# A change to a kernel

A Trainium2 kernel in Tile. Each change is traced through the code before it is run; then its result is given, and at the end why.

## The inputs

From the reference program:

~~~python
kernel_name = 'mk_prb_d1_jaxref_r8_c9dc63'
_drawn_inputs = setup_inputs
def setup_inputs(seed: int=0):
    np.random.seed(seed)
    _w = jnp.asarray
    def _L0_attn_setup():
        import jax, jax.numpy as jnp
        import numpy as np
        HEADS = 16
        SCALE = 8.0
        EPS = 1e-12
        def _l2norm(t):
            n = jnp.sqrt(jnp.sum(t * t, axis=-1, keepdims=True))
            return t / jnp.maximum(n, EPS)
        key = jax.random.key(seed)
        k0, k1, k2, k3, k4 = jax.random.split(key, 5)
        b, n, d = (1, 512, 128)
        w_scale = 1.0 / np.sqrt(d)
        return {'x': jax.random.normal(k0, (b, n, d), dtype=jnp.float32), 'Wq': jax.random.normal(k1, (d, d), dtype=jnp.float32) * w_scale, 'Wk': jax.random.normal(k2, (d, d), dtype=jnp.float32) * w_scale, 'Wv': jax.random.normal(k3, (d, d), dtype=jnp.float32) * w_scale, 'Wo': jax.random.normal(k4, (d, d), dtype=jnp.float32) * w_scale}
    _L0_attn_in = _L0_attn_setup()
    def _L0_ffn_setup():
        import jax, jax.numpy as jnp
        import numpy as np
        B, S, H, M, E, K = (4, 256, 128, 512, 8, 2)
        key = jax.random.key(seed)
        ks = jax.random.split(key, 6)
        x = jax.random.normal(ks[0], (B, S, H), dtype=jnp.float32)
        Wr = jax.random.normal(ks[1], (E, H), dtype=jnp.float32) * (1.0 / np.sqrt(H))
        W1 = jax.random.normal(ks[2], (E, M, H), dtype=jnp.float32) * np.sqrt(2.0 / (H + M))
        b1 = jax.random.normal(ks[3], (E, M), dtype=jnp.float32) * 1e-06
        W2 = jax.random.normal(ks[4], (E, H, M), dtype=jnp.float32) * np.sqrt(2.0 / (H + M))
        b2 = jax.random.normal(ks[5], (E, H), dtype=jnp.float32) * 1e-06
        return {'x': x, 'Wr': Wr, 'W1': W1, 'b1': b1, 'W2': W2, 'b2': b2}
    _L0_ffn_in = _L0_ffn_setup()
    _d = {'L0_attn_x': _L0_attn_in['x'], 'L0_attn_Wq': _L0_attn_in['Wq'], 'L0_attn_Wk': _L0_attn_in['Wk'], 'L0_attn_Wv': _L0_attn_in['Wv'], 'L0_attn_Wo': _L0_attn_in['Wo'], 'L0_ffn_Wr': _L0_ffn_in['Wr'], 'L0_ffn_W1': _L0_ffn_in['W1'], 'L0_ffn_b1': _L0_ffn_in['b1'], 'L0_ffn_W2': _L0_ffn_in['W2'], 'L0_ffn_b2': _L0_ffn_in['b2']}
    _x0 = _d['L0_attn_x']
    _d['L0_attn_x'] = jax.random.normal(jax.random.fold_in(jax.random.key(seed), 1), (16, 512, 128), dtype=_x0.dtype)
    del _x0
    return _d
def setup_inputs(seed=0):
    import zlib
    import numpy as np
    out = dict(_drawn_inputs(seed))
    spreads = {}
    factors = {}
    for name, (base, spread) in spreads.items():
        noise = np.random.default_rng([zlib.crc32(name.encode()), seed]).standard_normal(out[name].shape)
        drawn = base * np.exp(spread * noise) if base else spread * noise
        out[name] = jnp.asarray(drawn.astype(out[name].dtype))
    for name, factor in factors.items():
        out[name] = (out[name] * factor).astype(out[name].dtype)
    return out
~~~

## The kernel

This version passes the check below.

~~~python
from contextlib import ExitStack
import concourse.bass as bass
import concourse.tile as tile
from concourse import mybir
from concourse.bass import ts
from concourse.masks import make_identity
from concourse._compat import with_exitstack
F32 = mybir.dt.float32
I32 = mybir.dt.int32
AF = mybir.ActivationFunctionType
ALU = mybir.AluOpType
AX = mybir.AxisListType
PSUM = bass.MemoryType.PSUM
HEADS = 16
SCALE = 8.0
L2_EPS = 1e-12
LN_EPS = 1e-5
@with_exitstack
def attention_moe_kernel(
    ctx: ExitStack,
    tc: tile.TileContext,
    x: bass.AP,
    wq: bass.AP,
    wk: bass.AP,
    wv: bass.AP,
    wo: bass.AP,
    wrT: bass.AP,
    w1T: bass.AP,
    b1T: bass.AP,
    w2T: bass.AP,
    b2: bass.AP,
    out: bass.AP,
):
    nc = tc.nc
    B, S, D = x.shape
    E = wrT.shape[1]
    M = w1T.shape[2]
    P = 128
    NC = S // P
    NM = M // P
    DH = D // HEADS
    VW = 32
    NQKV = 3 * D
    NG = 4
    GB = 4
    LAG = 2
    NS = 3
    PER = NG * NS
    T = B * S
    NT = B * NC
    BT = 2 * P
    NB = 2 * T // BT + E - 1
    NR = 3
    NFILL = -(-NB * BT // (P * NR))
    SLOTS = NFILL * P * NR
    ROW = D + 2
    FIRST = B - 3
    const = ctx.enter_context(tc.tile_pool(name="const", bufs=1))
    keep = ctx.enter_context(tc.tile_pool(name="keep", bufs=1))
    x_sb = []
    def load_x(b):
        t = keep.tile([P, NC, D], F32, tag=f"x{b}", name=f"x{b}")
        nc.sync.dma_start(t, x[b].rearrange("(c p) d -> p c d", p=P))
        x_sb.append(t)
    wall = const.tile([P, NQKV], F32, name="wall")
    wr_sb = const.tile([P, 32], F32, name="wr_sb")
    wo_sb = const.tile([P, D], F32, name="wo_sb")
    b1_sb = const.tile([P, E, NM], F32, name="b1_sb")
    nc.vector.memset(wr_sb, 0.0)
    nc.scalar.dma_start(wr_sb[:, :E], wrT)
    for n, w in enumerate((wq, wk, wv)):
        nc.scalar.dma_start(wall[:, n * D : (n + 1) * D], w)
    nc.scalar.dma_start(wo_sb, wo)
    nc.scalar.dma_start(b1_sb, b1T)
    for b in range(B):
        load_x(b)
    dram = ctx.enter_context(
        tc.tile_pool(name="dram", bufs=1, space=bass.MemoryType.DRAM)
    )
    slots = dram.tile([SLOTS, ROW], F32, name="slots")
    results = dram.tile([2 * T, D], F32, name="results")
    ident = const.tile([P, P], F32, name="ident")
    make_identity(nc, ident)
    hm4 = const.tile([P, NG, P // (NG * DH)], F32, name="hm4")
    nc.gpsimd.memset(hm4, 1.0)
    for sign, base in ((1, 0), (-1, DH - 1)):
        nc.gpsimd.affine_select(
            out=hm4,
            in_=hm4,
            compare_op=ALU.is_ge,
            fill=0.0,
            base=base,
            pattern=[[-sign * DH, NG], [-sign * NG * DH, P // (NG * DH)]],
            channel_multiplier=sign,
        )
    hmask = const.tile([P, NG], F32, name="hmask")
    nc.vector.tensor_reduce(hmask, hm4, AX.X, ALU.add)
    causal = const.tile([P, P], F32, name="causal")
    nc.gpsimd.memset(causal, 1.0)
    nc.gpsimd.affine_select(
        out=causal, in_=causal, compare_op=ALU.is_ge, fill=0.0, base=0,
        pattern=[[1, P]], channel_multiplier=-1,
    )
    tri = const.tile([P, E, E], F32, name="tri")
    nc.gpsimd.memset(tri, 1.0)
    nc.gpsimd.affine_select(
        out=tri,
        in_=tri,
        compare_op=ALU.is_gt,
        fill=0.0,
        base=0,
        pattern=[[1, E], [-1, E]],
        channel_multiplier=0,
    )
    xnT2 = [
        keep.tile([P, 2, S], F32, tag=f"xnT{b}", name=f"xnT{b}") for b in range(0, B, 2)
    ]
    xnT = [xnT2[b // 2][:, b % 2] for b in range(B)]
    wsel = keep.tile([P, 2, NT], F32, name="wsel")
    pos = keep.tile([P, 2, NT], I32, name="pos")
    bexp = keep.tile([P, NB], F32, name="bexp")
    bexp_i = keep.tile([P, NB], I32, name="bexp_i")
    bias1 = keep.tile([P, NB, NM], F32, name="bias1")
    pool = lambda name, bufs, **kw: ctx.enter_context(
        tc.tile_pool(name=name, bufs=bufs, **kw)
    )
    p1 = pool("p1", 1)
    p2 = pool("p2", 2)
    sm = pool("sm", 2)
    exp_p = pool("exp_p", 6)
    ps_sim = pool("ps_sim", 3, space=PSUM)
    ps_av = pool("ps_av", 1, space=PSUM)
    ps_m = pool("ps_m", 1, space=PSUM)
    def misc(name):
        return ps_m.tile([P, 512], F32, tag="misc", name=name)
    vaugs = [
        p1.tile([P, NC, HEADS, VW], F32, tag=f"vaug{n}", name=f"vaug{n}") for n in range(2)
    ]
    rctx = ExitStack()
    rs = rctx.enter_context(tc.tile_pool(name="rs", bufs=1))
    rows = [
        rs.tile([P, NC, ROW], F32, tag=f"rows{b}", name=f"rows{b}") for b in range(B)
    ]
    sels = [rs.tile([P, NT, E], F32, tag=f"sel{k}", name=f"sel{k}") for k in range(2)]
    st = rs.tile([P, NT, 6], F32, name="st")
    rstd = rs.tile([P, NT], F32, name="rstd")
    shift = rs.tile([P, NT], F32, name="shift")
    ones = rs.tile([P, P], F32, name="ones")
    upper = rs.tile([P, P], F32, name="upper")
    count_up = rs.tile([P, NB], I32, name="count_up")
    iota_b = rs.tile([P, NB], F32, name="iota_b")
    steps_bt = rs.tile([P, T // BT], F32, name="steps_bt")
    back_e = rs.tile([P, E], F32, name="back_e")
    def scratch(name, n):
        return rs.tile([P, NB * E], F32, tag="scratch", name=name, bufs=2)[:, :n]
    def stats(b):
        for c in range(NC):
            nc.vector.bn_stats(st[:, b * NC + c], x_sb[b][:, c])
    def scales(b0, b1):
        cols = slice(b0 * NC, b1 * NC)
        n = (b1 - b0) * NC
        dif = sm.tile([P, n], F32, tag="dif", name=f"dif{b0}")
        var = sm.tile([P, n], F32, tag="var", name=f"var{b0}")
        even, odd = st[:, cols, 1], st[:, cols, 4]
        nc.vector.tensor_sub(dif, even, odd)
        nc.vector.tensor_mul(var, dif, dif)
        nc.vector.scalar_tensor_tensor(
            var, var, D / 4.0, st[:, cols, 2], ALU.mult, ALU.add
        )
        nc.vector.tensor_add(var, var, st[:, cols, 5])
        nc.vector.tensor_scalar(var, var, 1.0 / D, LN_EPS, ALU.mult, ALU.add)
        nc.scalar.activation(var, var, AF.Sqrt)
        nc.vector.reciprocal(rstd[:, cols], var)
        nc.vector.tensor_add(dif, even, odd)
        nc.vector.scalar_tensor_tensor(
            shift[:, cols], dif, -0.5, rstd[:, cols], ALU.mult, ALU.mult
        )
    def normalise(b):
        half = ps_sim.tile([P, 2, S], F32, tag="sim", name=f"xnt{b}")
        for n in range(2):
            for c in range(NC):
                i = (b + n) * NC + c
                nc.scalar.activation(
                    rows[b + n][:, c, :D], x_sb[b + n][:, c], AF.Identity,
                    bias=shift[:, i : i + 1], scale=rstd[:, i : i + 1],
                )
            for c in range(NC):
                nc.tensor.transpose(half[:, n, ts(c, P)], rows[b + n][:, c, :D], ident)
            if n or not b:
                to = xnT2[b // 2] if b else xnT[n]
                (nc.vector.tensor_copy if b % 4 else nc.scalar.copy)(
                    to, half if b else half[:, n]
                )
    logit = {}
    def logits(b0):
        lt = misc(f"lt{b0}")
        for g in range(GB):
            nc.tensor.matmul(
                lt[32 * g : 32 * g + 32], wr_sb, xnT[b0 + g], start=True, stop=True
            )
        ltT = scratch(f"ltT{b0}", S)
        nc.vector.tensor_copy(ltT, lt)
        pt = misc(f"lg{b0}")
        for c in range(NC):
            nc.tensor.transpose(pt[:, ts(c, P)], ltT[:, ts(c, P)], ident)
        lg = logit[b0] = rs.tile([P, GB * NC, E], F32, tag="lg", name=f"lg{b0}", bufs=4)
        nc.vector.tensor_copy(
            lg.rearrange("p (g c) e -> p c g e", g=GB),
            pt.rearrange("p (c g w) -> p c g w", g=GB, w=32)[:, :, :, :E],
        )
    def route(b0):
        n = GB * NC
        cols = slice(b0 * NC, b0 * NC + n)
        three = [P, n, E]
        wide = lambda t: t.unsqueeze(2).to_broadcast(three)
        def new(name, shape=three):
            return rs.tile(shape, F32, tag=name, name=f"{name}{b0}")
        have = {}
        def first():
            have["tops"] = []
            pick(0, logit[b0])
        def pick(k, seen):
            lg, val = logit[b0], new("val")
            mx, at = new(f"mx{k}", [P, n]), new("at", [P, n])
            sel = sels[k][:, cols]
            nc.vector.tensor_reduce(mx, seen, AX.X, ALU.max)
            nc.vector.tensor_tensor(val, seen, wide(mx), ALU.is_equal)
            nc.vector.tensor_mul(val, val, back_e.unsqueeze(1).to_broadcast(three))
            nc.vector.tensor_reduce(at, val, AX.X, ALU.max)
            nc.vector.tensor_tensor(sel, val, wide(at), ALU.is_equal)
            have["tops"].append(mx)
            if not k:
                for g in range(GB):
                    nc.vector.tensor_scalar(
                        rows[b0 + g][:, :, D + 1], at[:, g * NC : (g + 1) * NC],
                        -1.0, float(E), ALU.mult, ALU.add,
                    )
        def second():
            rest = new("rest")
            nc.vector.scalar_tensor_tensor(
                rest, sels[0][:, cols], -3.0e38, logit[b0], ALU.mult, ALU.add
            )
            pick(1, rest)
        def weights():
            tops = have["tops"]
            pr, two = new("pr"), new("two", [P, 2, n])
            nc.vector.tensor_sub(pr, logit[b0], wide(tops[0]))
            nc.scalar.activation(pr, pr, AF.Exp)
            for k in range(2):
                nc.vector.tensor_sub(two[:, k], tops[k], tops[0])
            nc.scalar.activation(two, two, AF.Exp)
            have.update(pr=pr, two=two)
        def shares():
            pr, two = have["pr"], have["two"]
            sums = new("sums", [P, n])
            each = sums.unsqueeze(1).to_broadcast([P, 2, n])
            nc.vector.tensor_reduce(sums, pr, AX.X, ALU.add)
            nc.vector.reciprocal(sums, sums)
            nc.vector.tensor_mul(two, two, each)
            nc.vector.tensor_add(sums, two[:, 0], two[:, 1])
            nc.vector.reciprocal(sums, sums)
            nc.vector.tensor_mul(wsel[:, :, cols], two, each)
        return [first, second, weights, shares]
    def place():
        have = {}
        def per_expert(name, n=NT):
            return scratch(name, n * E).rearrange("p (n e) -> p n e", e=E)
        def new(name, shape):
            return rs.tile(shape, F32, tag=name, name=name)
        def count():
            both = have["both"] = per_expert("both")
            nc.vector.tensor_add(both, sels[0], sels[1])
            have["half"] = ps_sim.tile([P, 2, S], F32, tag="sim", name="before")
            cnt = have["cnt"] = new("cnt", [NT, E])
            for e in range(E):
                nc.tensor.matmul(
                    have["half"][:NT, 1, e : e + 1], both[:, :, e], ones[:, 0:1],
                    start=True, stop=True,
                )
            nc.vector.tensor_copy(cnt, have["half"][:NT, 1, :E])
        def before():
            cnt = have["cnt"]
            early = per_expert("early")[:NT]
            nc.vector.tensor_mul(
                early,
                cnt.unsqueeze(1).to_broadcast([NT, NT, E]),
                upper[:NT, :NT].unsqueeze(2).to_broadcast([NT, NT, E]),
            )
            total = misc("total")
            nc.tensor.matmul(total[:, :E], ones[:NT], cnt, start=True, stop=True)
            out = have["half"][:, 0].rearrange("p (n e) -> p n e", e=E)
            nc.tensor.matmul(out, upper, have["both"], start=True, stop=False)
            nc.tensor.matmul(out, ones[:NT], early, start=False, stop=True)
            tot = have["tot"] = new("tot", [P, E])
            nc.vector.tensor_copy(tot, total[:, :E])
        def starts():
            many = T // BT
            more = scratch("more", E * many).rearrange("p (e n) -> p e n", n=many)
            nblk, start, end = (new(n, [P, E]) for n in ("nblk", "start", "end"))
            nc.vector.tensor_tensor(
                more,
                have["tot"].unsqueeze(2).to_broadcast([P, E, many]),
                steps_bt.unsqueeze(1).to_broadcast([P, E, many]),
                ALU.is_gt,
            )
            nc.vector.tensor_reduce(nblk, more, AX.X, ALU.add)
            sq = new("sq", [P, E, E])
            nc.vector.tensor_mul(sq, tri, nblk.unsqueeze(1).to_broadcast([P, E, E]))
            nc.vector.tensor_reduce(start, sq, AX.X, ALU.add)
            nc.vector.tensor_add(end, start, nblk)
            nc.vector.tensor_single_scalar(start, start, float(BT), ALU.mult)
            have.update(start=start, end=end)
        def slot():
            have["slot"] = per_expert("slot")
            nc.vector.tensor_add(
                have["slot"],
                have["half"][:, 0].rearrange("p (n e) -> p n e", e=E),
                have["start"].unsqueeze(1).to_broadcast([P, NT, E]),
            )
        def choose(k):
            mine = per_expert(f"mine{k}")
            at = new("slot_k", [P, NT])
            nc.vector.tensor_mul(mine, have["slot"], sels[k])
            nc.vector.tensor_reduce(at, mine, AX.X, ALU.add)
            nc.vector.tensor_copy(pos[:, k], at)
            if k:
                sends.extend(
                    lambda k=k, i=i: send(k, i) for i in range(NT) for k in range(2)
                )
        def owners():
            past = per_expert("past", NB)
            nc.vector.tensor_tensor(
                past,
                iota_b.unsqueeze(2).to_broadcast([P, NB, E]),
                have["end"].unsqueeze(1).to_broadcast([P, NB, E]),
                ALU.is_ge,
            )
            nc.vector.tensor_reduce(bexp, past, AX.X, ALU.add)
            nc.vector.tensor_scalar_min(bexp, bexp, float(E - 1))
            nc.vector.tensor_copy(bexp_i, bexp)
        def bias(m):
            if not m:
                have["own"] = per_expert("own", NB)
                nc.vector.tensor_tensor(
                    have["own"],
                    bexp.unsqueeze(2).to_broadcast([P, NB, E]),
                    iota_b[:, :E].unsqueeze(1).to_broadcast([P, NB, E]),
                    ALU.is_equal,
                )
            part_m = per_expert(f"part_m{m}", NB)
            nc.vector.tensor_mul(
                part_m, have["own"],
                b1_sb[:, :, m].unsqueeze(1).to_broadcast([P, NB, E]),
            )
            nc.vector.tensor_reduce(bias1[:, :, m], part_m, AX.X, ALU.add)
        return [count, before, starts, slot, lambda: choose(0), lambda: choose(1), owners] + [
            lambda m=m: bias(m) for m in range(NM)
        ]
    selects, sends = [], []
    def send(k, i):
        with tc.issue_after(selects[-1].ins):
            dma = nc.gpsimd.indirect_dma_start(
                slots[:, :],
                bass.IndirectOffsetOnAxis(ap=pos[:, k, i : i + 1], axis=0),
                rows[i // NC][:, i % NC],
                None,
            )
        apart(dma, "sent")
    def apart(ins, group):
        tc.declare_no_dep(ins.ins, group=group, reason="rows of their own")
        tc.add_to_no_dep_group(group, ins.ins)
    stages = (((0, 0),), ((1, 0), (3, (NC - 1) * P)), ((2, 0),))
    live, plan = {}, {}
    def at_stage(t, step):
        plan.setdefault(t, []).append(step)
    def prep(b):
        t0 = PER * b
        s = live[b] = {}
        vaug = s["vaug"] = vaugs[b % 2]
        def proj(c):
            if not c:
                s["qkv"] = p1.tile([P, NC, NQKV], F32, tag="qkv", name=f"qkv{b}")
            pp = misc(f"proj{b}_{c}")
            nc.tensor.matmul(
                pp[:, :NQKV], xnT[b][:, ts(c, P)], wall, start=True, stop=True
            )
            nc.scalar.copy(s["qkv"][:, c], pp[:, :NQKV])
        heads = lambda t: t.rearrange("p c (h d) -> p c h d", d=DH)
        def squares():
            qkn = s["qkn"] = p1.tile([P, NC, 2 * D], F32, tag="qkn", name=f"qkn{b}")
            qk = s["qkv"][:, :, : 2 * D]
            nc.gpsimd.tensor_mul(qkn, qk, qk)
        def values():
            nc.gpsimd.tensor_copy(
                vaug[:, :, :, 0:DH], heads(s["qkv"][:, :, 2 * D : 3 * D])
            )
        n = NC * 2 * HEADS
        def sums():
            s["ss"] = sm.tile([P, n], F32, tag="ss", name=f"ss{b}", bufs=1)
            nc.vector.tensor_reduce(
                s["ss"].rearrange("p (c h) -> p c h", c=NC), heads(s["qkn"]), AX.X, ALU.add
            )
        def root_start():
            ss = s["ss"]
            y = s["rn"] = sm.tile([P, n], F32, tag="rn", name=f"rn{b}", bufs=1)
            nc.vector.tensor_scalar_max(ss, ss, L2_EPS * L2_EPS)
            nc.vector.tensor_scalar(
                y.bitcast(I32), ss.bitcast(I32), -0.5, float(0x5F3759DF),
                ALU.mult, ALU.add,
            )
            nc.vector.tensor_single_scalar(ss, ss, -0.5, ALU.mult)
        def root_step():
            ss, y = s["ss"], s["rn"]
            t = sm.tile([P, n], F32, tag="t", name=f"t{b}")
            nc.vector.tensor_mul(t, y, y)
            nc.vector.tensor_mul(t, t, ss)
            nc.vector.scalar_tensor_tensor(y, t, 1.5, y, ALU.add, ALU.mult)
        def scale():
            nc.vector.tensor_mul(
                heads(s["qkn"]),
                heads(s["qkv"][:, :, : 2 * D]),
                s["rn"].rearrange("p (c h) -> p c h", c=NC).unsqueeze(3).to_broadcast(
                    [P, NC, 2 * HEADS, DH]
                ),
            )
        def turn_q():
            pt = misc(f"qt{b}")
            for c in range(NC):
                nc.tensor.transpose(pt[:, ts(c, P)], s["qkn"][:, c, :D], ident)
            s["qT"] = p2.tile([P, S], F32, tag="qT", name=f"qT{b}")
            nc.vector.tensor_copy(s["qT"], pt)
        def turn_k():
            pt = misc(f"kt{b}")
            for c in range(NC):
                nc.tensor.transpose(pt[:, ts(c, P)], s["qkn"][:, c, D:], ident)
            kT = s["kT"] = p2.tile([P, NG, S], F32, tag="kT", name=f"kT{b}")
            for r in range(NG):
                if r < NG // 2:
                    nc.scalar.activation(
                        kT[:, r], pt, AF.Copy, scale=hmask[:, r : r + 1]
                    )
                else:
                    nc.vector.tensor_scalar_mul(kT[:, r], pt, hmask[:, r : r + 1])
        for c in range(NC):
            at_stage(t0 - 13 + c, lambda c=c: proj(c))
        at_stage(t0 - 9, squares)
        at_stage(t0 - 8, values)
        at_stage(t0 - 7, sums)
        at_stage(t0 - 6, root_start)
        at_stage(t0 - 6, root_step)
        at_stage(t0 - 6, root_step)
        at_stage(t0 - 5, root_step)
        at_stage(t0 - 4, scale)
        at_stage(t0 - 3, turn_q)
        at_stage(t0 - 2, turn_k)
    def scores(b, r, stage):
        s = live[b]
        blocks = stages[stage]
        width = sum((NC - j) * P for j, _ in blocks)
        halves = [
            ps_sim.tile([P, 2, S], F32, tag="sim", name=f"sim{b}_{r}_{stage}_{n}")
            for n in range(2)
        ]
        for j, col in blocks:
            for g in range(NG):
                group = slice(32 * g, 32 * g + 32)
                nc.tensor.matmul(
                    halves[g // 2][:, g % 2, col : col + (NC - j) * P],
                    s["kT"][group, r, ts(j, P)],
                    s["qT"][group, j * P :],
                    start=True,
                    stop=True,
                )
        exps = []
        for n, half in enumerate(halves):
            ex = exp_p.tile(
                [P, 2, width], F32, tag=f"ex{width}", name=f"ex{b}_{r}_{stage}_{n}",
                bufs=6 if width == S else 2,
            )
            nc.scalar.activation(ex, half[:, :, :width], AF.Exp, scale=SCALE)
            if len(blocks) == 1:
                diag = ex[:, :, :P]
                selects.append(nc.gpsimd.affine_select(
                    out=diag, in_=diag, compare_op=ALU.is_ge, fill=0.0, base=0,
                    pattern=[[0, 2], [1, P]], channel_multiplier=-1,
                ))
            exps.append(ex)
        return exps
    def mask(exps):
        for ex in exps:
            diag = ex.rearrange("p h (j q) -> p h j q", q=P)[:, :, :: NC - 1]
            nc.vector.tensor_mul(
                diag, diag, causal.unsqueeze(1).unsqueeze(1).to_broadcast([P, 2, 2, P])
            )
    def weigh(b, r, stage, ex, av):
        for j, col in stages[stage]:
            for g in range(NG):
                nc.tensor.matmul(
                    av[32 * g : 32 * g + VW, j * P :],
                    live[b]["vaug"][:, j, NG * g + r],
                    ex[g // 2][:, g % 2, col : col + (NC - j) * P],
                    start=(j == 0),
                    stop=(j == 2),
                )
        if stage == NS - 1:
            if not r:
                live[b]["mid"] = p1.tile([P, NG, S], F32, tag="mid", name=f"mid{b}")
            nc.vector.transpose(live[b]["mid"][:, r], av)
    NB32 = S // 32
    def finish(b):
        t0 = PER * b + PER + LAG
        s = live[b]
        cols = lambda t: t.rearrange("p r (c v) -> p r c v", v=VW)
        def divide():
            s["den"] = sm.tile([P, NG, NB32], F32, tag="den", name=f"den{b}", bufs=1)
            nc.vector.reciprocal(s["den"], cols(s["mid"])[:, :, :, DH])
        def product():
            s["o"] = p1.tile([P, NB32, NG, DH], F32, tag="o", name=f"o{b}")
            nc.vector.tensor_mul(
                s["o"],
                cols(s["mid"])[:, :, :, :DH].rearrange("p r c d -> p c r d"),
                s["den"].rearrange("p r c -> p c r").unsqueeze(3).to_broadcast(
                    [P, NB32, NG, DH]
                ),
            )
        def turn():
            s["oT"] = p1.tile([P, S], F32, tag="oT", name=f"oT{b}")
            nc.vector.transpose(s["oT"], s["o"].rearrange("p c r d -> p (c r d)"))
        def wout():
            po = misc(f"po{b}")
            for c in range(NC):
                nc.tensor.matmul(
                    po[:, ts(c, P)], s["oT"][:, ts(c, P)], wo_sb, start=True, stop=True
                )
            xb = x_sb[b].rearrange("p c d -> p (c d)")
            nc.vector.tensor_add(xb, po, xb)
            del live[b]
        for n, step in enumerate((divide, product, turn, wout)):
            at_stage(t0 - 1 + n, step)
        if b >= FIRST:
            late.append((t0 + 3, lambda: combine(b)))
    ep, late = {}, []
    def fetch(i):
        e = nc.sync.value_load(bexp_i[0:1, i : i + 1], min_val=0, max_val=E - 1)
        xg = ep["w_p"].tile([P, 2, ROW], F32, tag="xg", name=f"xg{i}")
        w1 = ep["w_p"].tile([P, M], F32, tag="w1", name=f"w1_{i}")
        w2 = ep["w_p"].tile([P, NM, D], F32, tag="w2", name=f"w2_{i}")
        bb = ep["w_p"].tile([P, D], F32, tag="bb", name=f"bb{i}")
        nc.sync.dma_start(
            xg, slots[i * BT : (i + 1) * BT].rearrange("(c p) w -> p c w", p=P)
        )
        nc.sync.dma_start(w1, w1T[:, bass.ds(e, 1)].rearrange("p a m -> p (a m)"))
        nc.sync.dma_start(w2, w2T[:, bass.ds(e, 1)].rearrange("p a m d -> p (a m) d"))
        nc.sync.dma_start(bb, b2[bass.ds(e, 1)].to_broadcast([P, D]))
        return dict(xg=xg, w1=w1, w2=w2, bb=bb)
    def turn_rows(i, s):
        pt = misc(f"xgt{i}")
        for c in range(2):
            nc.tensor.transpose(pt[:, ts(c, P)], s["xg"][:, c, :D], ident)
        s["xgT"] = ep["g_p"].tile([P, BT], F32, tag="xgT", name=f"xgT{i}")
        nc.vector.tensor_copy(s["xgT"], pt[:, :BT])
        s["to"] = ep["y_p"].tile([P, 2], I32, tag="to", name=f"to{i}")
        nc.vector.scalar_tensor_tensor(
            s["to"], s["xg"][:, :, D + 1], bexp[:, i : i + 1], s["xg"][:, :, D],
            ALU.not_equal, ALU.add,
        )
    def hidden(i, s):
        half = ps_sim.tile([P, 2, S], F32, tag="sim", name=f"ph{i}")
        ph = half.rearrange("p a (b s) -> p (a b) s", s=BT)
        for m in range(NM):
            nc.tensor.matmul(ph[:, m], s["w1"][:, ts(m, P)], s["xgT"], start=True, stop=True)
        s["gT"] = ep["g_p"].tile([P, NM, BT], F32, tag="gT", name=f"gT{i}")
        for m in range(NM):
            nc.scalar.activation(
                s["gT"][:, m], ph[:, m], AF.Gelu, bias=bias1[:, i, m : m + 1]
            )
    def mix(i, s):
        av = ps_av.tile([P, S], F32, tag="av", name=f"py{i}")
        py = av.rearrange("p (c d) -> p c d", d=D)
        for c in range(2):
            for m in range(NM):
                nc.tensor.matmul(
                    py[:, c], s["gT"][:, m, ts(c, P)], s["w2"][:, m],
                    start=(m == 0), stop=(m == NM - 1),
                )
        y = ep["y_p"].tile([P, 2, D], F32, tag="y", name=f"y{i}")
        nc.vector.tensor_add(
            y, py[:, :2], s["bb"].unsqueeze(1).to_broadcast([P, 2, D])
        )
        for c in range(2):
            apart(
                nc.gpsimd.indirect_dma_start(
                    results[:, :],
                    bass.IndirectOffsetOnAxis(ap=s["to"][:, c : c + 1], axis=0),
                    y[:, c],
                    None,
                    bounds_check=2 * T - 1,
                    oob_is_err=False,
                ),
                "results",
            )
    def experts():
        for name, bufs in (("w_p", 3), ("g_p", 2), ("y_p", 6)):
            ep[name] = ctx.enter_context(tc.tile_pool(name=name, bufs=bufs))
        got = [fetch(0), fetch(1)]
        turn_rows(0, got[0])
        for i in range(NB):
            if i + 2 < NB:
                got.append(fetch(i + 2))
            hidden(i, got[i])
            if i + 1 < NB:
                turn_rows(i + 1, got[i + 1])
            if pending:
                weigh(*pending.pop(0))
            elif i:
                mix(i - 1, got[i - 1])
                got[i - 1] = None
            if i == LAG - 1:
                for n in range(LAG - 1):
                    mix(n, got[n])
        mix(NB - 1, got[NB - 1])
        late.extend((0, lambda n=n: combine(n)) for n in range(FIRST))
    brought = {}
    def bring(b):
        yt = ep["g_p"].tile([P, NC, 2, D], F32, tag="yt", name=f"yt{b}")
        nc.sync.dma_start(
            yt,
            results[2 * S * b : 2 * S * (b + 1)].rearrange(
                "(c p k) d -> p c k d", p=P, k=2
            ),
        )
        brought[b] = yt
    def combine(b):
        if not brought:
            bring(b)
        if b + 1 < B:
            bring(b + 1)
        yt = brought.pop(b)
        cols = slice(b * NC, (b + 1) * NC)
        nc.vector.tensor_mul(
            yt,
            yt,
            wsel[:, :, cols].rearrange("p k c -> p c k").unsqueeze(3).to_broadcast(
                [P, NC, 2, D]
            ),
        )
        for k in range(2):
            (nc.vector if b == B - 1 else nc.gpsimd).tensor_add(
                x_sb[b], x_sb[b], yt[:, :, k]
            )
        nc.sync.dma_start(out[b].rearrange("(c p) d -> p c d", p=P), x_sb[b])
    ctx.enter_context(
        tc.manual_schedule(engines={mybir.EngineType.PE, mybir.EngineType.SP})
    )
    nc.gpsimd.memset(ones, 1.0)
    nc.gpsimd.affine_select(
        out=upper, in_=ones, compare_op=ALU.is_gt, fill=0.0, base=0,
        pattern=[[1, P]], channel_multiplier=-1,
    )
    def counting(out, n, first, step, per_partition):
        nc.gpsimd.iota(
            count_up[:, :n], pattern=[[step, n]], base=first,
            channel_multiplier=per_partition,
        )
        nc.vector.tensor_copy(out, count_up[:, :n])
    fill = scratch("fill", NR * ROW).rearrange("p (r w) -> p r w", w=ROW)
    nc.gpsimd.memset(fill, 0.0)
    nc.gpsimd.memset(fill[:, :, D : D + 1], float(2 * T))
    for k in range(NFILL):
        nc.sync.dma_start(
            slots[k * P * NR : (k + 1) * P * NR].rearrange("(p r) w -> p r w", r=NR),
            fill,
        )
    for t in vaugs:
        nc.gpsimd.memset(t, 0.0)
        nc.gpsimd.memset(t[:, :, :, DH : DH + 1], 1.0)
    for b in range(2):
        prep(b)
    def early(t):
        for step in plan.pop(t, []):
            step()
    stats(0)
    scales(0, 1)
    stats(1)
    scales(1, 2)
    normalise(0)
    for t in range(-13, -9):
        early(t)
    for b in range(2, B, 2):
        stats(b)
        stats(b + 1)
        scales(b, b + 2)
        normalise(b)
        if b == 2:
            for t in range(-9, -3):
                early(t)
        if b == 6:
            logits(0)
            for t in range(-3, -1):
                early(t)
        if b % GB == 2 and b > 6:
            logits(b - 2)
    early(-1)
    for b in range(B):
        counting(rows[b][:, :, D], NC, 2 * S * b, 2 * P, 2)
    counting(iota_b, NB, 0, 1, 0)
    counting(steps_bt, T // BT, 0, BT, 0)
    counting(back_e, E, E, -1, 0)
    logits(4)
    router = []
    for b in range(0, B, GB):
        router += route(b)
    router += place()
    pending, masks = [], []
    ctx.enter_context(
        tc.manual_schedule(
            engines={mybir.EngineType.DVE, mybir.EngineType.Activation}
        )
    )
    def stage(t, b, r, n):
        nonlocal av
        if b is not None:
            if n == 0:
                av = ps_av.tile([P, S], F32, tag="av", name=f"av{b}_{r}")
            ex = scores(b, r, n)
            if sends:
                sends.pop(0)()
        if masks:
            mask(masks.pop())
        if b is None or len(pending) == LAG:
            weigh(*pending.pop(0))
        if b is not None:
            pending.append((b, r, n, ex, av))
            if n == 1:
                masks.append(ex)
        due(t)
    def due(t):
        for step in plan.pop(t, []):
            step()
        if router:
            router.pop(0)()
        if late and late[0][0] <= t and t % 2:
            late.pop(0)[1]()
    av = None
    for b in range(B):
        if b + 2 < B:
            prep(b + 2)
        finish(b)
        if b == FIRST:
            while sends:
                sends.pop(0)()
            rctx.close()
            experts()
            late.sort(key=lambda x: x[0])
        for n in range(PER):
            stage(PER * b + n, b, n // NS, n % NS)
    t = PER * B
    while pending:
        stage(t, None, None, None)
        t += 1
    while plan or late:
        due(t)
        t += 1
def kernel(**inputs):
    import numpy as np
    import concourse.bacc as bacc
    from concourse.bass_utils import run_bass_kernel_spmd
    P = 128
    w1 = np.asarray(inputs["L0_ffn_W1"])
    w2 = np.asarray(inputs["L0_ffn_W2"])
    b1 = np.asarray(inputs["L0_ffn_b1"])
    E, M, D = w1.shape
    laid_out = {
        "x": inputs["L0_attn_x"],
        "wq": inputs["L0_attn_Wq"],
        "wk": inputs["L0_attn_Wk"],
        "wv": inputs["L0_attn_Wv"],
        "wo": inputs["L0_attn_Wo"],
        "wrT": np.asarray(inputs["L0_ffn_Wr"]).T,
        "w1T": w1.transpose(2, 0, 1),
        "b1T": b1.reshape(E, M // P, P).transpose(2, 0, 1),
        "w2T": w2.reshape(E, D, M // P, P).transpose(3, 0, 2, 1),
        "b2": inputs["L0_ffn_b2"],
    }
    nc = bacc.Bacc("TRN2", target_bir_lowering=False, num_devices=1)
    arrays, args = {}, []
    for name, a in laid_out.items():
        a = np.ascontiguousarray(a)
        arrays[f"in_{name}_dram"] = a
        args.append(
            nc.dram_tensor(
                f"in_{name}_dram", a.shape, mybir.dt.from_np(a.dtype), kind="ExternalInput"
            ).ap()
        )
    shape = np.asarray(inputs["L0_attn_x"]).shape
    args.append(nc.dram_tensor("out_0_dram", shape, F32, kind="ExternalOutput").ap())
    with tile.TileContext(nc) as tc:
        attention_moe_kernel(tc, *args)
    r = run_bass_kernel_spmd(nc, [arrays], core_ids=[0])
    return r.results[0]["out_0_dram"]
~~~

## The check

Each version is built for the chip and then run in the instruction-level simulator with its race detector on. The run must end, and the outputs must be finite and agree with the reference within bounds. A version can fail by a data race, a semaphore race, a deadlock, NaN or inf, wrong values, a read of memory that it has not written, or a refusal by the build. The simulator fills memory that was never written with NaN and refuses most reads of bytes that still belong to an earlier tile. Tile gives a tile its slot at its first write; tiles of one tag take their slots in the order in which the code first writes them, while other ready work may be reordered; a deadlock over slots is found when the kernel is built.

## Change 1, to the kernel above

~~~diff
--- before.py
+++ after.py
@@ -39,13 +39,14 @@
     NC = S // P
     NM = M // P
     DH = D // HEADS
-    VW = 32
+    VW = 12
+    TB = 32
     NQKV = 3 * D
     NG = 4
     GB = 4
     LAG = 2
-    NS = 3
-    PER = NG * NS
+    PAIR = 5
+    PER = NG // 2 * PAIR
     T = B * S
     NT = B * NC
     BT = 2 * P
@@ -127,7 +128,7 @@
     p1 = pool("p1", 1)
     p2 = pool("p2", 2)
     sm = pool("sm", 2)
-    exp_p = pool("exp_p", 6)
+    exp_p = pool("exp_p", 8)
     ps_sim = pool("ps_sim", 3, space=PSUM)
     ps_av = pool("ps_av", 1, space=PSUM)
     ps_m = pool("ps_m", 1, space=PSUM)
@@ -138,9 +139,9 @@
     ]
     rctx = ExitStack()
     rs = rctx.enter_context(tc.tile_pool(name="rs", bufs=1))
-    rows = [
-        rs.tile([P, NC, ROW], F32, tag=f"rows{b}", name=f"rows{b}") for b in range(B)
-    ]
+    rows_all = rs.tile([P, NT, ROW], F32, name="rows")
+    rows = [rows_all[:, b * NC : (b + 1) * NC] for b in range(B)]
+    lg = rs.tile([P, NT, E], F32, name="lg")
     sels = [rs.tile([P, NT, E], F32, tag=f"sel{k}", name=f"sel{k}") for k in range(2)]
     st = rs.tile([P, NT, 6], F32, name="st")
     rstd = rs.tile([P, NT], F32, name="rstd")
@@ -191,7 +192,6 @@
                 (nc.vector.tensor_copy if b % 4 else nc.scalar.copy)(
                     to, half if b else half[:, n]
                 )
-    logit = {}
     def logits(b0):
         lt = misc(f"lt{b0}")
         for g in range(GB):
@@ -203,64 +203,55 @@
         pt = misc(f"lg{b0}")
         for c in range(NC):
             nc.tensor.transpose(pt[:, ts(c, P)], ltT[:, ts(c, P)], ident)
-        lg = logit[b0] = rs.tile([P, GB * NC, E], F32, tag="lg", name=f"lg{b0}", bufs=4)
         nc.vector.tensor_copy(
-            lg.rearrange("p (g c) e -> p c g e", g=GB),
+            lg[:, b0 * NC : (b0 + GB) * NC].rearrange("p (g c) e -> p c g e", g=GB),
             pt.rearrange("p (c g w) -> p c g w", g=GB, w=32)[:, :, :, :E],
         )
-    def route(b0):
-        n = GB * NC
-        cols = slice(b0 * NC, b0 * NC + n)
-        three = [P, n, E]
+    def route():
+        three = [P, NT, E]
         wide = lambda t: t.unsqueeze(2).to_broadcast(three)
-        def new(name, shape=three):
-            return rs.tile(shape, F32, tag=name, name=f"{name}{b0}")
+        tops = [rs.tile([P, NT], F32, name=f"mx{k}") for k in range(2)]
+        at = rs.tile([P, NT], F32, name="at")
         have = {}
-        def first():
-            have["tops"] = []
-            pick(0, logit[b0])
-        def pick(k, seen):
-            lg, val = logit[b0], new("val")
-            mx, at = new(f"mx{k}", [P, n]), new("at", [P, n])
-            sel = sels[k][:, cols]
-            nc.vector.tensor_reduce(mx, seen, AX.X, ALU.max)
-            nc.vector.tensor_tensor(val, seen, wide(mx), ALU.is_equal)
+        def per_expert(name):
+            return scratch(name, NT * E).rearrange("p (n e) -> p n e", e=E)
+        def best(k):
+            seen = have["rest"] if k else lg
+            nc.vector.tensor_reduce(tops[k], seen, AX.X, ALU.max)
+            val = have["val"] = per_expert(f"val{k}")
+            nc.vector.tensor_tensor(val, seen, wide(tops[k]), ALU.is_equal)
+        def pick(k):
+            val = have["val"]
             nc.vector.tensor_mul(val, val, back_e.unsqueeze(1).to_broadcast(three))
             nc.vector.tensor_reduce(at, val, AX.X, ALU.max)
-            nc.vector.tensor_tensor(sel, val, wide(at), ALU.is_equal)
-            have["tops"].append(mx)
+        def mark(k):
+            nc.vector.tensor_tensor(sels[k], have["val"], wide(at), ALU.is_equal)
             if not k:
-                for g in range(GB):
-                    nc.vector.tensor_scalar(
-                        rows[b0 + g][:, :, D + 1], at[:, g * NC : (g + 1) * NC],
-                        -1.0, float(E), ALU.mult, ALU.add,
-                    )
-        def second():
-            rest = new("rest")
-            nc.vector.scalar_tensor_tensor(
-                rest, sels[0][:, cols], -3.0e38, logit[b0], ALU.mult, ALU.add
-            )
-            pick(1, rest)
+                nc.vector.tensor_scalar(
+                    rows_all[:, :, D + 1], at, -1.0, float(E), ALU.mult, ALU.add
+                )
+                rest = have["rest"] = per_expert("rest")
+                nc.vector.scalar_tensor_tensor(
+                    rest, sels[0], -3.0e38, lg, ALU.mult, ALU.add
+                )
         def weights():
-            tops = have["tops"]
-            pr, two = new("pr"), new("two", [P, 2, n])
-            nc.vector.tensor_sub(pr, logit[b0], wide(tops[0]))
+            pr = have["pr"] = per_expert("pr")
+            nc.vector.tensor_sub(pr, lg, wide(tops[0]))
             nc.scalar.activation(pr, pr, AF.Exp)
             for k in range(2):
-                nc.vector.tensor_sub(two[:, k], tops[k], tops[0])
-            nc.scalar.activation(two, two, AF.Exp)
-            have.update(pr=pr, two=two)
+                nc.vector.tensor_sub(wsel[:, k], tops[k], tops[0])
+            nc.scalar.activation(wsel, wsel, AF.Exp)
         def shares():
-            pr, two = have["pr"], have["two"]
-            sums = new("sums", [P, n])
-            each = sums.unsqueeze(1).to_broadcast([P, 2, n])
-            nc.vector.tensor_reduce(sums, pr, AX.X, ALU.add)
+            sums = rs.tile([P, NT], F32, name="sums")
+            each = sums.unsqueeze(1).to_broadcast([P, 2, NT])
+            nc.vector.tensor_reduce(sums, have["pr"], AX.X, ALU.add)
             nc.vector.reciprocal(sums, sums)
-            nc.vector.tensor_mul(two, two, each)
-            nc.vector.tensor_add(sums, two[:, 0], two[:, 1])
+            nc.vector.tensor_mul(wsel, wsel, each)
+            nc.vector.tensor_add(sums, wsel[:, 0], wsel[:, 1])
             nc.vector.reciprocal(sums, sums)
-            nc.vector.tensor_mul(wsel[:, :, cols], two, each)
-        return [first, second, weights, shares]
+            nc.vector.tensor_mul(wsel, wsel, each)
+        picks = [lambda f=f, k=k: f(k) for k in range(2) for f in (best, pick, mark)]
+        return picks, [weights, shares]
     def place():
         have = {}
         def per_expert(name, n=NT):
@@ -353,9 +344,9 @@
                 b1_sb[:, :, m].unsqueeze(1).to_broadcast([P, NB, E]),
             )
             nc.vector.tensor_reduce(bias1[:, :, m], part_m, AX.X, ALU.add)
-        return [count, before, starts, slot, lambda: choose(0), lambda: choose(1), owners] + [
-            lambda m=m: bias(m) for m in range(NM)
-        ]
+        return [count, before, starts, slot, lambda: choose(0), lambda: choose(1)], [
+            owners
+        ] + [lambda m=m: bias(m) for m in range(NM)]
     selects, sends = [], []
     def send(k, i):
         with tc.issue_after(selects[-1].ins):
@@ -369,8 +360,20 @@
     def apart(ins, group):
         tc.declare_no_dep(ins.ins, group=group, reason="rows of their own")
         tc.add_to_no_dep_group(group, ins.ins)
-    stages = (((0, 0),), ((1, 0), (3, (NC - 1) * P)), ((2, 0),))
+    W1, W2, W3 = P, 2 * P, 3 * P
+    stages, sums_of = [], []
+    for r in range(0, NG, 2):
+        stages += [
+            ((r, 0, 0),), ((r, 1, 0), (r, 3, W3)), ((r, 2, 0), (r + 1, 2, W2)),
+            ((r + 1, 0, 0),), ((r + 1, 1, 0), (r + 1, 3, W3)),
+        ]
+        n = len(stages) - PAIR
+        sums_of += [
+            ((n, 0),), ((n + 1, 0), (n + 1, 1)), ((n + 2, 0),),
+            ((n + 3, 0), (n + 2, 1)), ((n + 4, 0), (n + 4, 1)),
+        ]
     live, plan = {}, {}
+    PROJ = (-17, -13, -11, -9)
     def at_stage(t, step):
         plan.setdefault(t, []).append(step)
     def prep(b):
@@ -379,11 +382,14 @@
         vaug = s["vaug"] = vaugs[b % 2]
         def proj(c):
             if not c:
-                s["qkv"] = p1.tile([P, NC, NQKV], F32, tag="qkv", name=f"qkv{b}")
+                s["qkv"] = p2.tile([P, NC, NQKV], F32, tag="qkv", name=f"qkv{b}")
             pp = misc(f"proj{b}_{c}")
-            nc.tensor.matmul(
-                pp[:, :NQKV], xnT[b][:, ts(c, P)], wall, start=True, stop=True
-            )
+            for g in range(NG):
+                at = slice(32 * g, 32 * g + 32)
+                nc.tensor.matmul(
+                    pp[at, :NQKV], xnT[b][:, ts(NG * c + g, 32)], wall,
+                    start=True, stop=True,
+                )
             nc.scalar.copy(s["qkv"][:, c], pp[:, :NQKV])
         heads = lambda t: t.rearrange("p c (h d) -> p c h d", d=DH)
         def squares():
@@ -441,27 +447,20 @@
                     )
                 else:
                     nc.vector.tensor_scalar_mul(kT[:, r], pt, hmask[:, r : r + 1])
-        for c in range(NC):
-            at_stage(t0 - 13 + c, lambda c=c: proj(c))
-        at_stage(t0 - 9, squares)
-        at_stage(t0 - 8, values)
-        at_stage(t0 - 7, sums)
-        at_stage(t0 - 6, root_start)
-        at_stage(t0 - 6, root_step)
-        at_stage(t0 - 6, root_step)
-        at_stage(t0 - 5, root_step)
-        at_stage(t0 - 4, scale)
-        at_stage(t0 - 3, turn_q)
-        at_stage(t0 - 2, turn_k)
-    def scores(b, r, stage):
+        for c, t in enumerate(PROJ):
+            at_stage(t0 + t, lambda c=c: proj(c))
+        for t, step in (
+            (-9, squares), (-8, values), (-8, sums), (-7, root_start), (-7, root_step),
+            (-6, root_step), (-6, root_step), (-5, scale), (-4, turn_q), (-2, turn_k),
+        ):
+            at_stage(t0 + t, step)
+    def scores(b, n):
         s = live[b]
-        blocks = stages[stage]
-        width = sum((NC - j) * P for j, _ in blocks)
         halves = [
-            ps_sim.tile([P, 2, S], F32, tag="sim", name=f"sim{b}_{r}_{stage}_{n}")
-            for n in range(2)
+            ps_sim.tile([P, 2, S], F32, tag="sim", name=f"sim{b}_{n}_{h}")
+            for h in range(2)
         ]
-        for j, col in blocks:
+        for r, j, col in stages[n]:
             for g in range(NG):
                 group = slice(32 * g, 32 * g + 32)
                 nc.tensor.matmul(
@@ -471,46 +470,58 @@
                     start=True,
                     stop=True,
                 )
-        exps = []
-        for n, half in enumerate(halves):
-            ex = exp_p.tile(
-                [P, 2, width], F32, tag=f"ex{width}", name=f"ex{b}_{r}_{stage}_{n}",
-                bufs=6 if width == S else 2,
-            )
-            nc.scalar.activation(ex, half[:, :, :width], AF.Exp, scale=SCALE)
-            if len(blocks) == 1:
-                diag = ex[:, :, :P]
+        exps = s[n] = []
+        cols = [col for _, _, col in stages[n]]
+        step = (cols[-1] - cols[0] or S) // P
+        for h, half in enumerate(halves):
+            ex = exp_p.tile([P, 2, S], F32, tag="ex", name=f"ex{b}_{n}_{h}")
+            nc.scalar.activation(ex, half, AF.Exp, scale=SCALE)
+            exps.append(ex)
+        diags = [
+            ex.rearrange("p h (j q) -> p h j q", q=P)[:, :, ::step] for ex in exps
+        ]
+        if n % PAIR in (1, 4):
+            masks.append(diags)
+        else:
+            for diag in diags:
+                one = len(cols) == 1
+                if one:
+                    diag = diag[:, :, 0]
                 selects.append(nc.gpsimd.affine_select(
                     out=diag, in_=diag, compare_op=ALU.is_ge, fill=0.0, base=0,
-                    pattern=[[0, 2], [1, P]], channel_multiplier=-1,
+                    pattern=[[0, 2], [1, P]] if one else [[0, 2], [0, 2], [1, P]],
+                    channel_multiplier=-1,
                 ))
-            exps.append(ex)
-        return exps
-    def mask(exps):
-        for ex in exps:
-            diag = ex.rearrange("p h (j q) -> p h j q", q=P)[:, :, :: NC - 1]
+    def mask(diags):
+        for diag in diags:
             nc.vector.tensor_mul(
                 diag, diag, causal.unsqueeze(1).unsqueeze(1).to_broadcast([P, 2, 2, P])
             )
-    def weigh(b, r, stage, ex, av):
-        for j, col in stages[stage]:
+    def weigh(b, n):
+        nonlocal av
+        s = live[b]
+        last = n % PAIR in (2, 4)
+        for i, (m, part) in enumerate(sums_of[n]):
+            r, j, col = stages[m][part]
+            if not j:
+                av = ps_av.tile([P, S], F32, tag="av", name=f"av{b}_{r}")
             for g in range(NG):
                 nc.tensor.matmul(
                     av[32 * g : 32 * g + VW, j * P :],
-                    live[b]["vaug"][:, j, NG * g + r],
-                    ex[g // 2][:, g % 2, col : col + (NC - j) * P],
+                    s["vaug"][:, j, NG * g + r],
+                    s[m][g // 2][:, g % 2, col : col + (NC - j) * P],
                     start=(j == 0),
-                    stop=(j == 2),
-                )
-        if stage == NS - 1:
+                    stop=last and i == len(sums_of[n]) - 1,
+                )
+        if last:
             if not r:
-                live[b]["mid"] = p1.tile([P, NG, S], F32, tag="mid", name=f"mid{b}")
-            nc.vector.transpose(live[b]["mid"][:, r], av)
-    NB32 = S // 32
+                s["mid"] = p1.tile([P, NG, S], F32, tag="mid", name=f"mid{b}")
+            nc.vector.transpose(s["mid"][:, r], av)
+    NB32 = S // TB
     def finish(b):
         t0 = PER * b + PER + LAG
         s = live[b]
-        cols = lambda t: t.rearrange("p r (c v) -> p r c v", v=VW)
+        cols = lambda t: t.rearrange("p r (c v) -> p r c v", v=TB)
         def divide():
             s["den"] = sm.tile([P, NG, NB32], F32, tag="den", name=f"den{b}", bufs=1)
             nc.vector.reciprocal(s["den"], cols(s["mid"])[:, :, :, DH])
@@ -684,7 +695,7 @@
     stats(1)
     scales(1, 2)
     normalise(0)
-    for t in range(-13, -9):
+    for t in range(-17, -9):
         early(t)
     for b in range(2, B, 2):
         stats(b)
@@ -701,44 +712,41 @@
         if b % GB == 2 and b > 6:
             logits(b - 2)
     early(-1)
-    for b in range(B):
-        counting(rows[b][:, :, D], NC, 2 * S * b, 2 * P, 2)
+    counting(rows_all[:, :, D], NT, 0, 2 * P, 2)
     counting(iota_b, NB, 0, 1, 0)
     counting(steps_bt, T // BT, 0, BT, 0)
     counting(back_e, E, E, -1, 0)
     logits(4)
-    router = []
-    for b in range(0, B, GB):
-        router += route(b)
-    router += place()
+    (picks, later), (places, after) = route(), place()
+    router = picks + places
+    later += after
     pending, masks = [], []
     ctx.enter_context(
         tc.manual_schedule(
             engines={mybir.EngineType.DVE, mybir.EngineType.Activation}
         )
     )
-    def stage(t, b, r, n):
-        nonlocal av
+    def stage(t, b, n):
+        due_masks = masks[:]
+        del masks[:]
         if b is not None:
-            if n == 0:
-                av = ps_av.tile([P, S], F32, tag="av", name=f"av{b}_{r}")
-            ex = scores(b, r, n)
-            if sends:
-                sends.pop(0)()
-        if masks:
-            mask(masks.pop())
-        if b is None or len(pending) == LAG:
+            scores(b, n)
+            pending.append((b, n))
+            for _ in range(2 if t % PAIR == 1 else 1):
+                if sends:
+                    sends.pop(0)()
+        for diags in due_masks:
+            mask(diags)
+        if b is None or len(pending) > LAG:
             weigh(*pending.pop(0))
-        if b is not None:
-            pending.append((b, r, n, ex, av))
-            if n == 1:
-                masks.append(ex)
         due(t)
     def due(t):
         for step in plan.pop(t, []):
             step()
         if router:
             router.pop(0)()
+        elif later and not t % 3:
+            later.pop(0)()
         if late and late[0][0] <= t and t % 2:
             late.pop(0)[1]()
     av = None
@@ -753,10 +761,10 @@
             experts()
             late.sort(key=lambda x: x[0])
         for n in range(PER):
-            stage(PER * b + n, b, n // NS, n % NS)
+            stage(PER * b + n, b, n)
     t = PER * B
     while pending:
-        stage(t, None, None, None)
+        stage(t, None, None)
         t += 1
     while plan or late:
         due(t)
~~~

### Trace

1. The diff, hunk by hunk.
- Constants: `VW` 32 to 12, new `TB = 32`, `PAIR = 5`, `PER = NG // 2 * PAIR` = 10 (was 12).
- Pools: `exp_p` 6 to 8 slots. `vaugs` become `[P, NC, HEADS, 12]` through `VW`.
- `rows_all` and `lg` replace the per-batch tiles. `logits` writes slices of `lg`.
- `route()` works on all 64 columns, with values in the two `scratch` slots and `wsel` used in place.
- `place()` returns two lists.
- `stages` and `sums_of` pair two r values in five stages.
- `proj` issues four matmuls of 32 output partitions, and `qkv` moves to `p2`. The plan times change.
- `scores` uses one tag `ex` and puts diagonals in `masks` or through `affine_select`. `weigh` allocates `av` itself.
- `finish` splits columns by `TB`. The preamble range starts at -17, and one `counting` fills the row ids.
- `stage`, `due` and the drain loop are rewritten. `experts()` is unchanged.

2. Space. `exp_p` held 6 x 4096 + 2 x 2048 = 28672 bytes and now holds 8 x 4096 = 32768, so +4096. `qkv` adds 4 x 384 x 4 = 6144. Each `vaug` falls from 8192 to 3072, two of them -10240. The sum is 0. In `rs`, `lg` is 2048 as four slots of 512 were. The new `mx0`, `mx1`, `at` and `sums` come to 1024, while the removed `val`, `rest`, `pr` and `two` alone came to 1664. PSUM stays at 3 x 2 + 1 + 1 = 8 banks. Space closes.

3. Routing scratch, two slots of `NB * E` columns. With T = 8192, NB = 64 + 7 = 71, so 568 columns, and a value needs 512. Order: `val0`, `rest`, `val1`. `val1` takes the slot of `val0`, whose last reader is `mark(0)`, before it. `both` then takes the slot of `rest`, last read in `best(1)`, and `early` takes that of `val1`, last read in `mark(1)`. `more` evicts `both` after `before()` used it. `slot` then takes the slot of `early`, also used. `mine0` takes that of `more`, and `mine1` needs the slot of `slot`, which `choose(1)` still reads. Is that a cycle?

4. Step 3 has to be set against the same sequence under `place()`. `per_expert("mine1")` follows `mine0`, so rotation by count would take the slot of `slot`. Allocation is from freed slots, however: `mine0` is released after its reduce, while `slot` is still live, so `mine1` can take the slot of `mine0`. `place()` asks for this with unchanged lines. The later `pr` is consumed by `shares`, and `later` puts both before `owners`, so no new holder spans `place()`. `own` likewise stays while the `part_m` tiles alternate in the other slot. This closes.

5. Row ids. The old base was 2·S·b = 1024b with step 256 over four columns. The new one is 256·i over 64 columns, the same value at i = 4b + c. `count_up` has 71 columns. The first `sends` appear after `choose(1)`, long after `mark(0)` wrote column D + 1. This closes.

6. Projection. Group g of chunk c reads tokens 32(4c + g) onward and writes partitions 32g to 32g+31: rows 128c + 32g. All 128 partitions of `pp[:, :384]` are written before `nc.scalar.copy`. The four groups use different quadrants, so their `start=True` clears do not meet. This closes.

7. Score widths. `(r,0,0)` covers 512 columns, `(r,1,0)` with `(r,3,384)` covers 384 + 128, and `(r,2,0)` with `(r+1,2,256)` covers 256 + 256. The full-width `activation(ex, half)` reads only written columns. Diagonal steps: (384 - 0)/128 = 3 picks blocks 0 and 3. 256/128 = 2 picks 0 and 2. For one block the step is 4. All are right.

8. Slots of `ex`. At stage t, `scores` fills two, and `weigh` runs for t-2. If t-2 has n % 5 = 3, it also reads the tile of t-3. Live: t, t-1, t-2, t-3, eight tiles in eight slots. The tile of t-4 was last read no later than stage t-1. No deadlock.

9. Sums. n=0 gives j=0, n=1 gives j=1 and 3, n=2 gives j=2 and transposes. n=3 gives r+1 with j=0 (new `av`) and j=2, and n=4 gives j=1 and 3 and transposes. Each group starts with a full 512-column `start=True`. `mid` is allocated at n=2 with r=0. Coverage along columns is complete.

10. Coverage of `av` along partitions. The write is `av[32 * g : 32 * g + VW, j * P :]` with `VW = 12`: partitions 0-11, 32-43, 64-75 and 96-107. The read is `nc.vector.transpose(s["mid"][:, r], av)`, all 128 partitions. Who writes partitions 12-31 of each quadrant? Before, `vaug` had 32 columns, zeroed by `memset`, so the matmul wrote them. Now 20 partitions in each quadrant get nothing. The Trainium skill's PSUM page says that on inactive partitions of a written quadrant the bit is set and the data is untouched, so the matmul does not fill them.

11. Could an earlier writer supply these bytes? The first use of `ps_av` is `av0_0`. Every earlier PSUM user is in `ps_sim` or `ps_m`, whose banks are others. At weigh (0,2) the transpose therefore reads 80 partitions that were never written. After `experts()`, `mix` has written all 128 partitions as `py`, and the next `av` leaves 12-31 of each quadrant with that older tile's data.

12. Is the surplus harmless to the result? Through the 32x32 transpose it lands in columns 12-31 of each block of `mid`. `divide` reads column 8 and `product` reads columns 0-7, so the values never reach `out`. The read itself still touches bytes the check calls unwritten, and NaN would be stored in `mid`.

13. Masks. `scores(b, 9)` appends its diagonals, since 9 % 5 = 4, and `stage` applies them one stage later. At b = FIRST = 13, `pending` holds (12,8) and (12,9), and `experts()` runs `weigh(*pending.pop(0))` at i=0 and i=1 before any further `stage`. `weigh(12, 9)` thus reads unmasked blocks j=1 and j=3 of r=3. The mask comes only in `stage(130, 13, 0)`, after the read. In the old code the mask of n=1 was applied in the n=2 stage, so none was left over. Four heads of batch 12 attend to later tokens of the same block: finite but wrong on every schedule.

14. Elsewhere the mask of stage t is issued in t+1 and its sum in t+2, and the drain loop takes the masks before `weigh`. Only the crossing into `experts()` fails.

15. Ranking. The partial write of `av` is met at the first transpose of batch 0. The missing mask shows only at batch 12, and as a value in the final comparison. Both are certain from the printed lines. The forecast is a read of unwritten PSUM at the first `nc.vector.transpose`. Wrong values follow if that read is tolerated.

Verdict before the run: it reads memory that it has not written, or goes out of bounds (chance of passing: 4 in 100).

### Result

The version read memory that it had not written, or went out of bounds.

~~~text
RuntimeError: Attempt to read data for psum tensor av0_0_749 (id: 33) accessed memory that's partially uninitialized
~~~

## Trying a fix

Steps 10 and 11 found this fault: `av0_0` is the tile at `weigh` (0,2), "partially uninitialized" is partitions 12-31 of each quadrant, left out by `VW = 12`. The repair must write 32 partitions while keeping the 12-column storage. Step 13's missing mask before `experts()` is mended too.

~~~diff
--- before.py
+++ after.py
@@ -135,7 +135,11 @@
     def misc(name):
         return ps_m.tile([P, 512], F32, tag="misc", name=name)
+    VN = NC * HEADS * VW
     vaugs = [
-        p1.tile([P, NC, HEADS, VW], F32, tag=f"vaug{n}", name=f"vaug{n}") for n in range(2)
+        p1.tile([P, VN + TB - VW], F32, tag=f"vaug{n}", name=f"vaug{n}")
+        for n in range(2)
     ]
+    def by_head(t):
+        return t[:, :VN].rearrange("p (c h w) -> p c h w", h=HEADS, w=VW)
     rctx = ExitStack()
     rs = rctx.enter_context(tc.tile_pool(name="rs", bufs=1))
@@ -380,5 +384,6 @@
         t0 = PER * b
         s = live[b] = {}
-        vaug = s["vaug"] = vaugs[b % 2]
+        s["vaug"] = vaugs[b % 2]
+        vaug = by_head(s["vaug"])
         def proj(c):
             if not c:
@@ -507,7 +512,8 @@
                 av = ps_av.tile([P, S], F32, tag="av", name=f"av{b}_{r}")
             for g in range(NG):
+                v0 = (j * HEADS + NG * g + r) * VW
                 nc.tensor.matmul(
-                    av[32 * g : 32 * g + VW, j * P :],
-                    s["vaug"][:, j, NG * g + r],
+                    av[32 * g : 32 * g + TB, j * P :],
+                    s["vaug"][:, v0 : v0 + TB],
                     s[m][g // 2][:, g % 2, col : col + (NC - j) * P],
                     start=(j == 0),
@@ -685,5 +691,5 @@
     for t in vaugs:
         nc.gpsimd.memset(t, 0.0)
-        nc.gpsimd.memset(t[:, :, :, DH : DH + 1], 1.0)
+        nc.gpsimd.memset(by_head(t)[:, :, :, DH : DH + 1], 1.0)
     for b in range(2):
         prep(b)
@@ -759,4 +765,6 @@
                 sends.pop(0)()
             rctx.close()
+            while masks:
+                mask(masks.pop(0))
             experts()
             late.sort(key=lambda x: x[0])
~~~

Each matmul now takes 32 columns from its head's start, so every `av` partition is written. Rows 12-31 hold finite sums from neighbouring heads, which `divide` and `product` never read. The last window ends at 756 + 32 = 788, the tile's width. The pads add 160 bytes before rounding; `rs` shrank by more. Masks of (12,9) now precede its sums. The remaining risk is a fault in the new stage order that the first read hid. Chance of passing: 86 in 100.

The patched version passed the check.

The pass confirms that the partly written `av` is gone and that the new order builds and meets the bounds; the patched version was not run on a chip. The patch cures the fault: every partition of `av` is written. It gives up the 12-column matmul operand and adds two pads, but keeps the narrow `vaug` storage. The mask flush mends step 13's order; its need for the check is not proven.

## Why change 1 failed

The rule comes from the check: a read like this `nc.vector.transpose` may touch only bytes that the version has written, in every partition and column of the read, even for values that are discarded later. In the earlier kernel, `vaug` had 32 columns per head, with those past `DH` zeroed by `memset`, so each matmul wrote all 32 partitions of its quadrant.

A second rule rests on the code: whatever is deferred on pending work must be done before any other place consumes that work. The earlier kernel issued each mask within its own group of stages.

On a chip this read is harmless by the code: after the 32x32 transpose the surplus lies in columns 12-31, while `divide` reads column 8 and `product` columns 0-7. The Trainium skill's PSUM page says matmuls leave the data of inactive partitions untouched. The result never depended on those bytes.

The trace in hindsight. The forecast before the first run was right; steps 10 and 11 decided it. The last sentence of step 11 goes too far: `mix` writes only `py[:, c]` for two values of `c`, columns 0-255, so it leaves an older tile's data in those columns and none in columns 256-511.

Step 15 claims too much in "Wrong values follow if that read is tolerated", and in calling both faults certain as far as the final comparison goes. The missing mask changes values in four heads of batch 12, but whether that exceeds the check's bounds, whose size is not printed, the code alone does not settle. No printed run has the read mended and the mask still missing.

Step 13 stands as a trace of order: `weigh(12, 9)` at i = 1 precedes the mask issued in stage 130. The patched version issues that mask before `experts()`.

The pass also closes the space, scratch and slot doubts of steps 2, 4 and 8 for the build, with the small pads included.

To carry over. When a matmul's stationary operand is narrowed, compare the output partitions it still writes with those the next full-tile read covers, even if the surplus is discarded later. When masking is deferred by a stage, check every other place that pops the pending work.
